# A change to a kernel

A Trainium2 kernel in raw Bass. Each change is traced through the code before it is run; then its result is given, and at the end why.

## The inputs

The reference program's inputs, by name, type and shape:

~~~text
x: float32 [8, 100, 512]
ctx_2048: float32 [8, 361, 512]
L0_attn_proj_in_w: float32 [512, 512]
L0_attn_proj_in_b: float32 [512]
L0_attn_proj_out_w: float32 [512, 512]
L0_attn_proj_out_b: float32 [512]
L0_attn_A: float32 [512, 16]
L0_attn_B_w: float32 [16, 512]
L0_attn_C_w: float32 [512, 16]
L0_attn_D_param: float32 [512]
L0_xattn_ln_w: float32 [512]
L0_xattn_ln_b: float32 [512]
L0_xattn_wq: float32 [2048, 512]
L0_xattn_wq_scale: float32 []
L0_xattn_q_in_scale: float32 [512]
L0_xattn_wqx: float32 [2048, 512]
L0_xattn_wqx_scale: float32 []
L0_xattn_qx_in_scale: float32 [512]
L0_xattn_wk: float32 [1024, 512]
L0_xattn_wk_scale: float32 []
L0_xattn_k_in_scale: float32 [512]
L0_xattn_wv: float32 [1024, 512]
L0_xattn_wv_scale: float32 []
L0_xattn_v_in_scale: float32 [512]
L0_xattn_w_kv_x: float32 [2048, 512]
L0_xattn_qln_w: float32 [128]
L0_xattn_qln_b: float32 [128]
L0_xattn_kln_w: float32 [128]
L0_xattn_kln_b: float32 [128]
L0_xattn_qxln_w: float32 [128]
L0_xattn_qxln_b: float32 [128]
L0_xattn_kxln_w: float32 [128]
L0_xattn_kxln_b: float32 [128]
L0_xattn_wproj: float32 [512, 4096]
L0_xattn_proj_w_scale: float32 []
L0_xattn_proj_in_scale: float32 []
L0_xattn_proj_smooth: float32 [4096]
L0_ffn_w1: float32 [2048, 512]
L0_ffn_b1: float32 [2048]
L0_ffn_w2: float32 [512, 2048]
L0_ffn_b2: float32 [512]
L1_attn_wq: float32 [512, 3072]
L1_attn_wkv_a: float32 [512, 192]
L1_attn_wkv_b: float32 [128, 4096]
L1_attn_wo: float32 [2048, 512]
L1_xattn_q_w: float32 [512, 512]
L1_xattn_q_b: float32 [512]
L1_xattn_k_w: float32 [512, 512]
L1_xattn_k_b: float32 [512]
L1_xattn_v_w: float32 [512, 512]
L1_xattn_v_b: float32 [512]
L1_xattn_k_img_w: float32 [512, 512]
L1_xattn_k_img_b: float32 [512]
L1_xattn_v_img_w: float32 [512, 512]
L1_xattn_v_img_b: float32 [512]
L1_xattn_o_w: float32 [512, 512]
L1_xattn_o_b: float32 [512]
L1_xattn_norm_q_w: float32 [512]
L1_xattn_norm_k_w: float32 [512]
L1_xattn_norm_k_img_w: float32 [512]
L1_ffn_w_gate_up: float32 [4096, 512]
L1_ffn_w_proj: float32 [512, 2048]
~~~

## The kernel

This version passes the check below. Parts that the changes do not touch are left out, as marked.

~~~python
import numpy as np
import concourse.bass as bass
from concourse import mybir
from contextlib import ExitStack
F32 = mybir.dt.float32
BF16 = mybir.dt.bfloat16
F32R = mybir.dt.float32r
I16 = mybir.dt.int16
ACT = mybir.ActivationFunctionType
ALU = mybir.AluOpType
AX_X = mybir.AxisListType.X
P = 128
B, T, D = 8, 100, 512
N = B * T
C = D // P
HALF = N // 2
TC = 361
S = 16
# ... lines 19 to 42 left out
def layer_norm(nc, core, tag, src, dst, eps, affine=None, fetch=None):
    QUARTER = N // 4
    with ExitStack() as ctx:
# ... lines 46 to 48 left out
        spare = ctx.enter_context(nc.sbuf_tensor(f"{tag}_spare", [P, 1], F32))
# ... lines 50 to 88 left out
        def _(dve):
            for i, tok in enumerate(quarters):
                dve.wait_ge(mean_ready, i + 1)
                dve.tensor_tensor(cen[:, :, tok], src[:, :, tok], spread(mean_ps[i]), ALU.subtract).then_inc(cen_ready, 1)
            for i, tok in enumerate(quarters):
                dve.wait_ge(std_ready, i + 1)
                dve.reciprocal(std[:, tok], std[:, tok]).then_inc(inv_ready, 1)
# ... lines 96 to 98 left out
def load_stage(nc, core, a):
    loaded = core.sem("loaded")
    with ExitStack() as ctx:
        block = ctx.enter_context(nc.Block())
        @block.sync
        def _(sp):
            sp.dma_start(core.X[:, :, :], a["x"]).then_inc(loaded, 16)
# ... lines 106 to 117 left out
def mixer_stage(nc, core, a):
    X = core.X
    with ExitStack() as ctx:
        def sb(name, shape, dt=F32):
            return ctx.enter_context(nc.sbuf_tensor(f"mix_{name}", shape, dt))
        w_in, w_out = sb("w_in", [P, C, D]), sb("w_out", [P, C, D])
# ... lines 124 to 146 left out
        def cols(h):
# ... lines 148 to 151 left out
        def _(sp):
            sp.dma_start(w_in[:, :, :], a["mix_w_in"]).then_inc(sem["w_in_in"], 16)
# ... lines 154 to 210 left out
        def _(act):
# ... lines 212 to 217 left out
            for h in range(2):
                act.wait_ge(sem["delta_mm"], h + 1)
                act.activation(d_abs[:, cols(h)], core.bank[4 + h][:, 0:HALF], ACT.Abs).then_inc(sem["delta_act"], 1)
# ... lines 221 to 225 left out
        def _(dve):
# ... lines 227 to 240 left out
            for h in range(2):
                dve.wait_ge(sem["delta_mm"], h + 1)
                dve.scalar_tensor_tensor(delta[:, cols(h)], core.bank[4 + h][:, 0:HALF], 0.0, d_abs[:, cols(h)],
                                         ALU.max, ALU.add).then_inc(sem["delta_ready"], 1)
            dve.wait_ge(sem["delta_ready"], 2)
            for n, (l, h) in enumerate(lag_groups):
# ... lines 247 to 251 left out
                dve.tensor_tensor(by_batch(to)[:, :, 0:m], by_batch(core.bank[n % 4][:, 0:HALF])[:, :, 0:m],
                                  by_batch(delta[:, cols(h)])[:, :, 0:m], ALU.mult).then_inc(sem["prod_ready"], 1)
            for h in range(2):
                dve.wait_ge(sem["state_mm"], h + 1)
                dve.tensor_copy(state[:, cols(h)], core.bank[4 + h][0:S, 0:HALF]).then_inc(sem["state_ready"], 1)
            for n, (c, h) in enumerate(groups):
                dve.wait_ge(sem["y_mm"], n + 1)
                dve.scalar_tensor_tensor(y[:, c, cols(h)], xp[:, c, cols(h)], core.param("D_param", c),
                                         core.bank[n % 4][:, 0:HALF], ALU.mult, ALU.add).then_inc(sem["y_ready"], 1)
            for n, (c, h) in enumerate(groups):
# ... lines 262 to 264 left out
                dve.scalar_tensor_tensor(res[:, n % 4, :], core.bank[n % 4][:, 0:HALF], core.param("proj_out_b", c),
                                         X[:, c, cols(h)], ALU.add, ALU.add).then_inc(sem["out_res"], 1)
        @block.gpsimd
        def _(pool):
            for n, (l, h) in enumerate(lag_groups):
# ... lines 270 to 275 left out
                out = by_batch(acc[:, cols(h)])[:, :, l * LAGS:T]
                pool.tensor_tensor(out, out, by_batch(prod[:, n % 4, :])[:, :, 0:m],
                                   ALU.add).then_inc(sem["acc_ready"], 1)
            for n, (c, h) in enumerate(groups):
                pool.wait_ge(sem["out_res"], n + 1)
                pool.tensor_tensor(X[:, c, cols(h)], X[:, c, cols(h)], res[:, n % 4, :],
                                   ALU.add).then_inc(sem["out_ready"], 1)
G = 8
KINDS = ("q_in", "k_in", "v_in", "qx_in")
KIND_COLS = (256, 128, 128, 256)
GW = sum(KIND_COLS)
# ... lines 287 to 291 left out
def quantise_inputs(nc, core, lno, xq):
    with ExitStack() as ctx:
        def sb(name, shape, dt=F32):
            return ctx.enter_context(nc.sbuf_tensor(f"qi_{name}", shape, dt))
# ... lines 296 to 298 left out
        S_ = {n: core.sem(f"qi_{n}") for n in ("recip_done", "scaled", "clip_done", "exponent", "magic", "summed", "rounded")}
# ... lines 300 to 310 left out
        def _(dve):
            for n, kind in enumerate(KINDS):
                dve.reciprocal(rscale[:, n, :], core.params[:, PARAM_AT[kind]:PARAM_AT[kind] + C]).then_inc(
                    S_["recip_done"], 1)
            for n in range(4):
# ... lines 316 to 326 left out
                dve.tensor_tensor(total[:, r], y[:, r], m[:, r], ALU.add).then_inc(S_["summed"], 1)
        @block.gpsimd
        def _(pool):
            for n in range(4):
                pool.wait_ge(S_["summed"], n + 1)
                pool.tensor_tensor(xq[:, n], total[:, n % 2], m[:, n % 2], ALU.subtract).then_inc(S_["rounded"], 1)
def quantised_attention_stage(nc, core, a):
    X, psum, ctxT = core.X, core.psum, core.ctx
    with ExitStack() as outer:
        xq = outer.enter_context(nc.sbuf_tensor("qa_xq", [P, 4, C, N], BF16))
        w_raw = outer.enter_context(nc.sbuf_tensor("qa_w_raw", [P, C, GW], F32))
        with ExitStack() as ctx:
            lno = ctx.enter_context(nc.sbuf_tensor("qa_lno", [P, C, N], F32))
            ctx_in, w0_in = nc.alloc_semaphore("context_in"), nc.alloc_semaphore("qa_w0_in")
            def fetch_context(sp):
                sp.dma_start(w_raw[:, :, :], a["qa_w"][0]).then_inc(w0_in, 16)
                for b in range(B):
                    sp.dma_start(ctxT[:, :, b * TC:(b + 1) * TC], a["context"][b]).then_inc(ctx_in, 16)
            layer_norm(nc, core, "ln_in", X, lno, 1e-5, ("ln_w", "ln_b"), fetch=fetch_context)
# ... lines 346 to 348 left out
        grouped_attention(nc, core, a, xq, w_raw, ctx_in, w0_in)
        core.held += [ctx_in, w0_in]
        core.release()
def grouped_attention(nc, core, a, xq, w_raw, ctx_in, w0_in):
    X, psum, ctxT = core.X, core.psum, core.ctx
    R2 = TILES[2][1]
    with ExitStack() as ctx:
        def sb(name, shape, dt=F32):
            return ctx.enter_context(nc.sbuf_tensor(f"qa_{name}", shape, dt))
# ... lines 358 to 364 stand in the diff
        st, mv, sd, nmr = sb("st", [P, 8, 6]), sb("mv", [P, 8, 2]), sb("sd", [P, 8]), sb("nmr", [P, 3])
        wsc, wsc2 = sb("wsc", [P, 5]), sb("wsc2", [P, 5])
        out_scale, spare = sb("out_scale", [P, 1]), sb("spare", [P, 1])
        mx, nm, sums, rsum = sb("mx", [T, 4]), sb("nm", [T, 4]), sb("sums", [T, 4]), sb("rsum", [T, 4])
        prob = sb("prob", [T, 2, TC + T])
# ... lines 370 to 379 stand in the diff
            "pt_out_act", "pt_out_dve", "o_mm", "o_read", "y_clip", "y_exp", "y_magic", "y_sum",
            "catq_ready", "proj_mm", "proj_out")}
        def pairs(engine, step):
            for s in range(2):
                for b in range(B):
                    step(s, s, b, B * s + b)
            with engine.Fori(1, G // 2) as pair:
                for s in range(2):
                    for b in range(B):
                        step(pair * 2 + s, s, b, pair * (2 * B) + (B * s + b))
        def early(n, than):
            return isinstance(n, int) and n < than
# ... lines 392 to 420 stand in the diff
            ident = core.ident
            def project_tokens(g, s, b, n):
                if b == 0:
                    pe.wait_ge(S_["w_lo"], g * C + C)
                if not early(n, 1):
                    pe.wait_ge(S_["tok_nrm"], n)
                at = 0
                for kind, width in enumerate(KIND_COLS):
                    for part in range(3):
                        for k in range(C):
                            mm = pe.matmul(psum[0:T, 2 + at // 512, at % 512:at % 512 + width],
                                           xq[:, kind, k, b * T:(b + 1) * T], w3[:, s, part, k, at:at + width],
                                           start=(part == 0 and k == 0), stop=(part == 2 and k == C - 1))
                    at += width
                mm.then_inc(S_["tok_mm"], 1)
            def project_context(g, s, b, n):
                if b == 0:
                    pe.wait_ge(S_["kv_in"], g * 16 + 16)
                if early(n, 1):
# ... lines 440 to 442 left out
                for i, (t0, rows) in enumerate(TILES):
                    for k in range(C):
                        mm = pe.matmul(psum[0:rows, i // 2, (i % 2) * 256:(i % 2) * 256 + 256],
                                       ctxT[:, k, b * TC + t0:b * TC + t0 + rows], kv_raw[:, s, k, :],
                                       start=(k == 0), stop=(k == C - 1))
                mm.then_inc(S_["ctx_mm"], 1)
# ... lines 449 to 457 left out
            def scores(n):
                pe.wait_ge(S_["tt_out"], n + 1)
                pe.wait_ge(S_["tx_out"], n + 1)
                if not early(n, 1):
# ... lines 462 to 466 left out
            def turn_probs(n):
                pe.wait_ge(S_["prob_ready"], n + 1)
                for i, (t0, rows) in enumerate(TILES):
                    for h in range(2):
                        at = (2 * i + h) % 4
                        pe.transpose(psum[0:rows, 6 + i // 2, at * T:(at + 1) * T],
# ... lines 473 to 477 left out
            def weigh_values(b, n):
                pe.wait_ge(S_["pt_out_act"], n + 1)
                pe.wait_ge(S_["pt_out_dve"], n + 1)
                pe.matmul(psum[:, 6, 0:2 * T], v[:, b % 2, :], pT[0:T, 6:8, :], start=True, stop=True)
                for i, (t0, rows) in enumerate(TILES):
# ... lines 483 to 499 stand in the diff
                    project_context(g, s, b, n)
                project_tokens(g, s, b, n)
                if not early(n, 1):
                    scores(n - 1)
# ... lines 504 to 521 stand in the diff
                act.wait_ge(S_["tx_mm"], n + 1)
                act.activation(kxT[:, :], psum[:, 5, 0:TC], ACT.Identity, scale=core.param("kxln_w"),
                               bias=core.param("kxln_b")).then_inc(S_["tx_out"], 1)
                act.wait_ge(S_["tt_mm"], n + 1)
                act.activation(qT[:, 0:2, :], psum[:, 7, 0:2 * T].rearrange("p (h t) -> p h t", t=T), ACT.Identity,
# ... lines 527 to 544 left out
            def step(g, s, b, n):
                if not early(n, 1):
# ... lines 547 to 560 left out
            turned_out(G * B - 1)
            exps(G * B - 1)
            probs_out(G * B - 1)
        @block.vector
        def _(dve):
            def split_w(g, slot, k):
                u = g * C + k
                if k == 0:
                    if early(g, 1):
                        dve.wait_ge(w0_in, 16)
                    else:
                        dve.wait_ge(S_["w_in"], g * 16)
                at = 0
                for kind, width in zip(KINDS, KIND_COLS):
                    last = dve.tensor_scalar(w_raw[:, k, at:at + width], w_raw[:, k, at:at + width],
                                             core.param(kind, k), None, ALU.mult)
                    at += width
                last.then_inc(S_["w_scaled"], 1)
                dve.wait_ge(S_["w_scaled"], u + 1)
                dve.tensor_copy(w3[:, slot, 0, k, :], w_raw[:, k, :]).then_inc(S_["w_hi"], 1)
                dve.wait_ge(S_["w_hi"], u + 1)
                dve.tensor_tensor(w_raw[:, k, :], w_raw[:, k, :], w3[:, slot, 0, k, :], ALU.subtract).then_inc(
# ... lines 583 to 601 stand in the diff
                for i, (bank, c0) in enumerate(token_at):
                    dve.bn_stats(st[0:T, 3 + i, :], psum[0:T, bank, c0:c0 + P]).then_inc(S_["tok_st"], 1)
                dve.wait_ge(S_["tok_st"], n * 5 + 5)
                dve.tensor_scalar(v[:, b % 2, :], psum[0:T, 2, 384:512], core.param("wv_scale")[0:T], None, ALU.mult)
                for i in range(5):
                    last = dve.bn_aggr(mv[0:T, 3 + i, :], st[0:T, 3 + i, :])
                last.then_inc(S_["tok_mv"], 1)
            def context_stats(n):
                dve.wait_ge(S_["ctx_mm"], n + 1)
# ... lines 611 to 619 left out
            def normalise_heads(n):
                dve.wait_ge(S_["sd_ready"], n + 1)
                dve.reciprocal(sd[:, :], sd[:, :]).then_inc(S_["recip_done"], 1)
# ... lines 623 to 627 left out
                for i, (bank, c0) in enumerate(token_at):
                    last = dve.tensor_scalar(nrm_t[:, i, :], psum[0:T, bank, c0:c0 + P], mv[0:T, 3 + i, 0:1],
                                             sd[0:T, 3 + i:4 + i], ALU.subtract, ALU.mult)
# ... lines 631 to 637 left out
            def normalise_probs(n):
                dve.wait_ge(S_["exp_done"], n + 1)
                dve.reciprocal(rsum[:, :], sums[:, :]).then_inc(S_["rsum_ready"], 1)
# ... lines 641 to 649 left out
                dve.tensor_copy(pT[0:T, 6:8, :], psum[0:T, 7, 2 * T:4 * T].rearrange("p (i t) -> p i t", t=T)).then_inc(
                    S_["pt_out_dve"], 1)
            def quantise(g, s, b, n):
                if b == 0:
                    dve.wait_ge(S_["rsm_ready"], g + 1)
# ... lines 655 to 660 stand in the diff
                dve.tensor_scalar(ym[:, :, :].bitcast(I16), yb[:, :, :].bitcast(I16), EXPONENT_BITS, None,
                                  ALU.bitwise_and).then_inc(S_["y_exp"], 1)
# ... lines 663 to 673 stand in the diff
                token_stats(b, n)
                if not early(n, 1):
                    maxima(n - 1)
                if not early(n, 1):
                    normalise_probs(n - 1)
                context_stats(n)
                if not early(n, 1):
# ... lines 681 to 694 stand in the diff
            for i, name in enumerate(names):
                dve.tensor_copy(wsc[:, i:i + 1], core.param(name)).then_inc(S_["scales"], 1)
            dve.wait_ge(S_["scales"], 5)
            dve.tensor_tensor(wsc2[:, :], wsc[:, :], wsc[:, :], ALU.mult).then_inc(S_["scales"], 1)
            dve.tensor_tensor(out_scale[:, :], core.param("proj_in_scale"), core.param("proj_w_scale"),
                              ALU.mult).then_inc(S_["scales"], 1)
            dve.memset(mv[:, :, :], 0.0).then_inc(S_["scales"], 1)
            dve.wait_ge(S_["scales"], 8)
            pairs(dve, step)
            last = G * B - 1
# ... lines 705 to 743 stand in the diff
FC = F // P
def split_activations(nc, core, tag, parts):
    with ExitStack() as ctx:
        hi = core.sem(f"{tag}_hi")
        block = ctx.enter_context(nc.Block())
        @block.scalar
        def _(act):
            for c in range(C):
                act.activation(parts[:, 0, c, :], core.X[:, c, :], ACT.Copy).then_inc(hi, 1)
        @block.vector
        def _(dve):
            for c in range(C):
                dve.wait_ge(hi, c + 1)
                dve.tensor_tensor(parts[:, 1, c, :], core.X[:, c, :], parts[:, 0, c, :], ALU.subtract)
# ... lines 758 to 763 left out
def split_and_measure(nc, core, parts, raws, raw_in, half):
    with ExitStack() as ctx:
        def sb(name, shape, dt=F32):
            return ctx.enter_context(nc.sbuf_tensor(f"tf_{name}", shape, dt))
# ... lines 768 to 770 left out
        S_ = {n: core.sem(f"tf_{n}") for n in (
            "hi", "mag_ready", "totalled", "all_sum", "scale_ready")}
        block = ctx.enter_context(nc.Block())
        @block.scalar
        def _(act):
            for c in range(C):
                act.activation(parts[:, 0, c, :], core.X[:, c, :], ACT.Copy).then_inc(S_["hi"], 1)
# ... lines 778 to 794 left out
        def _(dve):
            for c in range(C):
                dve.wait_ge(S_["hi"], c + 1)
                dve.tensor_tensor(parts[:, 1, c, :], core.X[:, c, :], parts[:, 0, c, :], ALU.subtract)
            n = 0
            for i, raw in enumerate(raws):
# ... lines 801 to 804 left out
                dve.tensor_scalar(scale[:, i:i + 1], core.bank[i][:, 0:1], 1.0 / (D * F), 1e-8, ALU.mult,
# ... lines 806 to 809 left out
def ternary_feed_forward(nc, core, parts, raws, half):
    X, psum = core.X, core.psum
    LEAD = 3
    with ExitStack() as ctx:
        def sb(name, shape, dt=F32):
            return ctx.enter_context(nc.sbuf_tensor(f"tff_{name}", shape, dt))
        w_up, w_down = sb("w_up", [P, C, F], F32R), sb("w_down", [P, FC, D], F32R)
        low_up, low_down = sb("low_up", [P, C, P], BF16), sb("low_down", [P, D], BF16)
        hid = sb("hid", [P, 2, HALF])
        h2 = sb("h2", [P, 2, 2, HALF], F32R)
        S_ = {n: core.sem(f"tff_{n}") for n in (
            "low_ready", "w_ready", "h_mm", "hid_ready", "hi_ready", "h2_ready", "y_all", "y_out")}
# ... lines 822 to 829 left out
        def cols(j):
            return slice(j * P, (j + 1) * P) if isinstance(j, int) else bass.ds(j * P, P)
        def at(t, j):
            return t[:, j] if isinstance(j, int) else t[:, bass.ds(j, 1)].rearrange("p j o -> p (j o)")
        block = ctx.enter_context(nc.Block())
        @block.tensor
        def _(pe):
            def hidden(half_at, j):
                if half_at == 0:
                    pe.wait_ge(S_["w_ready"], j + 1)
                for k in range(C):
                    for part in range(2):
                        mm = pe.matmul(psum[:, 4 + j % 2, 0:HALF], w_up[:, k, j * P:(j + 1) * P],
                                       parts[:, part, k, half_at * HALF:(half_at + 1) * HALF],
                                       start=(part == 0 and k == 0), stop=(part == 1 and k == C - 1))
                mm.then_inc(S_["h_mm"], 1)
            def down(half_at, j):
                pe.wait_ge(S_["h2_ready"], half_at * FC + j + 1)
                for c in range(C):
                    for part in range(2):
# ... lines 850 to 873 left out
        def _(dve):
            def ternary(j):
# ... lines 876 to 878 left out
                dve.tensor_scalar(low_down[:, :], at(raws[1], j), half[:, 3:4], None, ALU.is_lt).then_inc(S_["low_ready"], 1)
# ... lines 880 to 882 left out
                dve.scalar_tensor_tensor(at(w_down, j), at(raws[1], j), half[:, 2:3], low_down[:, :],
                                         ALU.is_gt, ALU.subtract).then_inc(S_["w_ready"], 1)
            for j in range(LEAD):
                ternary(j)
            for half_at in range(2):
                def chunk(j, m, r, ahead):
                    dve.wait_ge(S_["hi_ready"], m + 1)
                    dve.tensor_tensor(h2[:, r, 1, :], hid[:, r, :], h2[:, r, 0, :], ALU.subtract).then_inc(S_["h2_ready"], 1)
# ... lines 891 to 895 left out
                for c in range(C):
                    dve.scalar_tensor_tensor(X[:, c, tok], psum[:, c, 0:HALF], core.param("b2", c), X[:, c, tok],
                                             ALU.add, ALU.add).then_inc(S_["y_out"], 1)
# ... lines 899 to 908 left out
def gated_feed_forward(nc, core, parts, w, w_in):
    X, psum = core.X, core.psum
    with ExitStack() as ctx:
        def sb(name, shape, dt=F32):
            return ctx.enter_context(nc.sbuf_tensor(f"gf_{name}", shape, dt))
# ... lines 914 to 918 left out
        S_ = {n: core.sem(f"gf_{n}") for n in (
            "zeroed", "h_mm", "gate_ready", "hid_ready", "hi_ready", "h2_ready",
            "y_all", "y_out", "sq_ready", "ssq_ready", "ssq_mm", "rms_ready", "inv_ready", "scaled_ready")}
        block = ctx.enter_context(nc.Block())
        @block.tensor
        def _(pe):
            def hidden(half, j):
                if half == 0 and j % 4 == 0:
                    pe.wait_ge(w_in[j // 4], 16)
# ... lines 928 to 971 left out
        def _(dve):
            dve.memset(ssq[:, :, :], 0.0).then_inc(S_["zeroed"], 1)
            for half in range(2):
                with dve.Fori(0, FC // 2) as i:
                    for r in range(2):
# ... lines 977 to 982 left out
                        dve.tensor_tensor(h2[:, r, 1, :], hid[:, r, :], h2[:, r, 0, :], ALU.subtract).then_inc(S_["h2_ready"], 1)
# ... lines 984 to 986 left out
                dve.reciprocal(rms[:, half, :], rms[:, half, :]).then_inc(S_["inv_ready"], 1)
                dve.wait_ge(S_["inv_ready"], half + 1)
                for c in range(C):
# ... lines 990 to 992 left out
                    dve.tensor_tensor(X[:, c, tok], X[:, c, tok], scaled[:, c % 2, :], ALU.add).then_inc(S_["y_out"], 1)
        @block.gpsimd
        def _(pool):
# ... lines 996 to 998 left out
            for half in range(2):
                base = half * FC
                with pool.Fori(0, FC // 2) as i:
                    for r in range(2):
# ... lines 1003 to 1006 left out
                        pool.tensor_tensor(ssq[:, half, :], ssq[:, half, :], sq[:, r, :],
                                           ALU.add).then_inc(S_["ssq_ready"], 1)
# ... lines 1009 to 1021 left out
NOPE, ROPE, LORA, HEADS = 128, 64, 128, 16
# ... lines 1023 to 1025 left out
def latent_attention_stage(nc, core, a, Y, made, scratch, stored):
# ... lines 1027 to 1032 left out
    X, psum = core.X, core.psum
# ... lines 1034 to 1046 left out
    with ExitStack() as ctx:
        def sb(name, shape, dt=F32):
            return ctx.enter_context(nc.sbuf_tensor(f"la_{name}", shape, dt))
# ... lines 1050 to 1065 left out
        S_ = {n: core.sem(f"la_{n}") for n in (
            "wa_in", "tables_in", "wq_in", "wkv_in", "wo_in", "lat_mm", "lat_out", "krot_ready", "masks",
            "unit_mm", "act", "dve", "swap_ready", "s_mm", "max_done", "nm_ready", "exp_done", "rsum_ready",
            "prob_ready", "pt_mm", "pt_out", "o_mm", "o_out", "proj_mm", "proj_out", "copied",
            "gw_ready", "mag_ready", "sign_ready", "sum_mm", "scale_ready", "big_ready", "big_scale", "what_ready",
            "diff_ready", "made_ready")}
        block = ctx.enter_context(nc.Block())
        def cols(h):
# ... lines 1074 to 1081 left out
        def _(sp):
            def load_gated(g, x):
                sp.wait_ge(S_["gw_ready"], g * 4 + x + 1)
                sp.dma_start(raw[:, x % 2], a["gf_w"][bass.ds(g, 1), x].rearrange("g p u o -> p (g u) o")).then_inc(
# ... lines 1086 to 1090 left out
            with sp.Fori(0, QUADS) as g:
# ... lines 1092 to 1094 left out
                sp.dma_start(w_q[:, :, :], a["la_q"][bass.ds(g, 1)].rearrange("g p c o -> p (g c) o")).then_inc(S_["wq_in"], 16)
                sp.dma_start(w_kv[:, :], a["la_kv"][bass.ds(g, 1)].rearrange("g p o -> p (g o)")).then_inc(S_["wkv_in"], 16)
                load_gated(g, 2)
                load_gated(g, 3)
                sp.wait_ge(S_["proj_mm"], g * 2 * C + 1)
                sp.dma_start(w_o[:, :, :], a["la_o"][bass.ds(g, 1)].rearrange("g p c o -> p (g c) o")).then_inc(S_["wo_in"], 16)
        @block.tensor
        def _(pe):
# ... lines 1103 to 1133 left out
            with pe.Fori(0, QUADS) as g:
                pe.wait_ge(S_["wq_in"], 16 * g + 16)
                pe.wait_ge(S_["wkv_in"], 16 * g + 16)
                for q, (kind, i, h) in enumerate(units):
# ... lines 1138 to 1141 left out
                    if kind in ("q", "rot"):
                        at = i * NOPE if kind == "q" else 4 * NOPE + i * P
# ... lines 1144 to 1156 left out
                    if q in sum_after:
                        x, y = sum_after[q]
                        if (x, y) == (0, 0):
                            pe.wait_ge(S_["proj_out"], g * 2 * C + 2)
# ... lines 1161 to 1182 left out
                for i in range(2 * C):
                    c, h = i // 2, i % 2
                    pe.wait_ge(S_["proj_out"], g * 2 * C + i + 1)
# ... lines 1186 to 1188 left out
                    mm.then_inc(S_["proj_mm"], 1)
# ... lines 1190 to 1192 left out
        def _(act):
# ... lines 1194 to 1208 left out
            for h in range(2):
                act.wait_ge(S_["lat_mm"], h + 1)
                act.activation(lat[:, cols(h)], psum[:, h, 0:HALF], ACT.Copy).then_inc(S_["lat_out"], 1)
# ... lines 1212 to 1215 left out
            act.activation(spare[:, 1:2], core.eps[1.0], ACT.Copy).then_inc(S_["proj_mm"], 1)
            act.activation(spare[:, 3:4], core.eps[1.0], ACT.Copy).then_inc(S_["gw_ready"], 2)
            act.activation(Y[:, :, :], X[:, :, :], ACT.Copy).then_inc(S_["copied"], 1)
# ... lines 1219 to 1235 left out
        def _(dve):
# ... lines 1237 to 1280 left out
            for h in range(2):
                for j in range(2):
                    rows = slice(j * ROPE, (j + 1) * ROPE)
                    dve.tensor_tensor(k_rot[rows, j, cols(h)], by_cos[rows, h, :], by_sin[rows, h, :],
                                      ALU.add).then_inc(S_["krot_ready"], 1)
# ... lines 1286 to 1294 left out
            dve.memset(mx[:, 0, 1:2], 0.0).then_inc(S_["proj_out"], 2)
# ... lines 1296 to 1298 left out
            with dve.Fori(0, QUADS) as g:
                for q, (kind, i, h) in enumerate(units):
# ... lines 1301 to 1310 left out
                    elif kind == "swap":
                        dve.wait_ge(S_["dve"], unit_out(g, ("rot", i, h)))
                        dve.tensor_tensor(q_rot[:, i, cols(h)], by_cos[:, i, :], psum[:, q % RING, 0:HALF],
                                          ALU.add).then_inc(S_["dve"], 1)
# ... lines 1315 to 1322 left out
                for b in range(B):
# ... lines 1324 to 1327 left out
                    dve.reciprocal(rsum[:, r, :], sums[:, r, :]).then_inc(S_["rsum_ready"], 1)
# ... lines 1329 to 1334 left out
                for i in range(2 * C):
                    c, h = i // 2, i % 2
                    dve.wait_ge(S_["proj_mm"], g * 2 * C + i + 2)
                    dve.tensor_tensor(Y[:, c, cols(h)], Y[:, c, cols(h)], psum[:, 6 + i % 2, 0:HALF],
                                      ALU.add).then_inc(S_["proj_out"], 1)
# ... lines 1340 to 1345 left out
        def _(pool):
            def through(g, x):
# ... lines 1348 to 1350 left out
                pool.tensor_tensor(diff[:, :, :], what[:, r], gw[:, r], ALU.subtract).then_inc(S_["diff_ready"], 1)
                pool.wait_ge(S_["diff_ready"], j + 3)
                pool.tensor_tensor(made[:, r], gw[:, r], diff[:, :, :], ALU.add).then_inc(S_["made_ready"], 1)
            pool.memset(diff[:, 0, 0:1], 0.0).then_inc(S_["diff_ready"], 2)
            pool.memset(diff[:, 0, 1:2], 0.0).then_inc(S_["made_ready"], 2)
            def quad(g):
# ... lines 1357 to 1368 left out
HD = 32
IT_SCALE = float(1.0 / np.sqrt(np.float32(HD)))
def image_text_stage(nc, core, a):
    X = core.X
    with ExitStack() as outer:
# ... lines 1374 to 1377 left out
        with nc.sbuf_tensor("it_context", [P, C, B * TC], F32) as ctxT:
# ... lines 1379 to 1383 left out
def image_text_projections(nc, core, a, qn, kT, v, row, ctxT):
    X, psum = core.X, core.psum
    with ExitStack() as ctx:
        def sb(name, shape, dt=F32):
            return ctx.enter_context(nc.sbuf_tensor(f"itp_{name}", shape, dt))
        w = [sb(f"w{i}", [P, C, D]) for i in range(3)]
        sq, rms = sb("sq", [P, C, HALF]), sb("rms", [P, 2, HALF])
        S_ = {n: core.sem(f"itp_{n}") for n in ("w_q", "w_ki", "w_kt", "w_vi", "w_vt", "kq_mm", "kq_out", "sq_ready", "sq_summed",
                                                "ssq_mm", "rms_ready", "inv_ready", "normed", "v_mm", "v_out")}
# ... lines 1393 to 1396 left out
        def root(act, n):
# ... lines 1398 to 1400 left out
            act.activation(rms[:, n % 2, 0:width(groups[n])], psum[:, 4 + n % 2, 0:width(groups[n])], ACT.Sqrt,
                           scale=1.0 / D, bias=core.eps[1e-6]).then_inc(S_["rms_ready"], 1)
# ... lines 1403 to 1492 left out
        def _(dve):
            for n, g in enumerate(groups):
                dve.wait_ge(S_["sq_ready"], n + 1)
                for i, terms in enumerate((2, 1)):
# ... lines 1497 to 1499 left out
                    dve.tensor_tensor(into, into, other, ALU.add).then_inc(S_["sq_summed"], 1)
                dve.wait_ge(S_["rms_ready"], n + 1)
                r = rms[:, n % 2, 0:width(g)]
                dve.reciprocal(r, r).then_inc(S_["inv_ready"], 1)
# ... lines 1504 to 1511 left out
def image_text_attention(nc, core, a, qn, kT, v, row, oT):
    X, psum = core.X, core.psum
    PAIRS = HEADS // 2
    R2 = TILES[2][1]
    with ExitStack() as ctx:
        def sb(name, shape, dt=F32):
            return ctx.enter_context(nc.sbuf_tensor(f"it_{name}", shape, dt))
# ... lines 1519 to 1526 left out
        S_ = {n: core.sem(f"it_{n}") for n in (
            "wo_in", "last_in", "vb_ready", "q_ready", "s_mm", "max_done", "nm_ready", "exp_done", "pt_mm",
            "pt_act", "pt_dve", "o_mm", "rs_ready", "o_parts", "o_out", "ot_mm", "ot_out", "proj_mm", "proj_out")}
# ... lines 1530 to 1548 left out
        def _(pe):
# ... lines 1550 to 1560 left out
            def weigh(b, p):
# ... lines 1562 to 1568 left out
                for j in range(2):
                    h = 2 * p + j
                    cols = slice(h * HD, (h + 1) * HD)
# ... lines 1572 to 1617 left out
            for i in range(2 * C):
                c, h = i // 2, i % 2
                if i >= 4:
                    pe.wait_ge(S_["proj_out"], i - 3)
# ... lines 1622 to 1624 left out
                mm.then_inc(S_["proj_mm"], 1)
        @block.scalar
        def _(act):
            def exps(b, s, p):
                n, r = b * PAIRS + p, p % 2
                act.wait_ge(S_["nm_ready"], n + 1)
                for j in range(2):
                    for seg, (x0, x1) in enumerate(((0, IMG), (IMG, TC))):
                        at, h = 2 * seg + j, 2 * p + j
# ... lines 1634 to 1648 left out
        def _(dve):
# ... lines 1650 to 1704 left out
            for i in range(2 * C):
                c, h = i // 2, i % 2
                dve.wait_ge(S_["proj_mm"], i + 1)
                xs = X[:, c, h * HALF:(h + 1) * HALF]
# ... lines 1709 to 1726 left out
def build(nc, a, stages="ABCDEF"):
    with ExitStack() as ctx:
        core = Core(nc)
        core.psum = ctx.enter_context(nc.psum_tensor("psum", [P, 8, 512], F32))
        core.bank = [core.psum[:, i, :] for i in range(8)]
        def sb(name, shape, dt=F32):
            return ctx.enter_context(nc.sbuf_tensor(name, shape, dt))
        core.X = sb("X", [P, C, N])
        core.params = sb("params", [P, NPARAM])
        core.ident, core.avg = sb("ident", [P, P]), sb("avg", [P, P])
        core.ones = sb("ones", [P, P])
        core.same64 = sb("same64", [P, P], BF16)
        consts = sb("consts", [P, 5])
        core.eps = {1e-5: consts[:, 0:1], 1e-6: consts[:, 1:2], 1.0: consts[:, 2:3],
                    float(np.finfo(np.float32).eps): consts[:, 3:4], -1.0: consts[:, 4:5]}
        core.param = lambda name, c=0: core.params[:, PARAM_AT[name] + c:PARAM_AT[name] + c + 1]
# ... lines 1743 to 1750 left out
        if "B" in stages:
            with nc.sbuf_tensor("context", [P, C, B * TC], F32) as core.ctx:
# ... lines 1753 to 1772 left out
        if "D" in stages:
            with nc.sbuf_tensor("residual", [P, C, N], F32) as Y, \
                    nc.sbuf_tensor("gf_made", [P, 2, 3, D], F32R) as made:
# ... lines 1776 to 1785 left out
        if "F" in stages:
            with nc.sbuf_tensor("gf_w", [P, FC, 3, D], F32R) as w:
                w_in = [nc.alloc_semaphore(f"gf_w_in{i}") for i in range(4)]
# ... lines 1789 to 1832 left out
def lay_out(i):
    i = {k: np.asarray(v) for k, v in i.items()}
    l0, l1 = "L0_xattn_", "L1_xattn_"
    src = dict(proj_in_b="L0_attn_proj_in_b", proj_out_b="L0_attn_proj_out_b", D_param="L0_attn_D_param",
# ... lines 1837 to 1842 left out
               smooth=l0 + "proj_smooth", b1="L0_ffn_b1", b2="L0_ffn_b2", q_b=l1 + "q_b", k_b=l1 + "k_b",
# ... lines 1844 to 1846 left out
    for name in PARAM_WIDTHS:
        cols = columns(i[src[name]])
        if name == "smooth":
            cols = cols.reshape(P, 2, 8, 2).transpose(0, 2, 1, 3).reshape(P, 32)
# ... lines 1851 to 1853 left out
    return dict(
# ... lines 1855 to 1869 left out
        qa_w=repeat_first(group_major([(i[l0 + "wq"], 256), (i[l0 + "wk"], 128), (i[l0 + "wv"], 128), (i[l0 + "wqx"], 256)])),
        qa_kv=repeat_first(group_major([(i[l0 + "w_kv_x"][:1024], 128), (i[l0 + "w_kv_x"][1024:], 128)])),
        qa_o=repeat_first(i[l0 + "wproj"].T.reshape(2, 8, 2, P, D).transpose(1, 3, 0, 2, 4).reshape(8, P, 4, D)),
# ... lines 1873 to 1886 left out
~~~

## The check

Each version is built for the chip and then run in the instruction-level simulator with its race detector on. The run must end, and the outputs must be finite and agree with the reference within bounds. A version can fail by a data race, a semaphore race, a deadlock, NaN or inf, wrong values, a read of memory that it has not written, or a refusal by the build. The simulator fills memory that was never written with NaN and refuses most reads of bytes that still belong to an earlier tile.

## Change 1, to the kernel above

~~~diff
--- before.py
+++ after.py
@@ -358,7 +358,7 @@
         kv_raw = sb("kv_raw", [P, 2, C, 256])
         o_raw, smooth = sb("o_raw", [P, 4, D]), sb("smooth", [P, 4])
         w3 = sb("w3", [P, 2, 3, C, GW], BF16)
-        o3 = sb("o3", [P, 2, 3, 4, D], BF16)
+        o2 = sb("o2", [P, 2, 4, D], F32R)
         qT, kT, kxT = sb("qT", [P, 4, T]), sb("kT", [P, T]), sb("kxT", [P, TC])
         v, vx = sb("v", [T, 2, P]), sb("vx", [P, 2, 3, P])
         nrm_x, nrm_t = sb("nrm_x", [P, 3, P]), sb("nrm_t", [T, 5, P])
@@ -370,10 +370,11 @@
         pT = sb("pT", [P, 8, T])
         rsm = sb("rsm", [P, 2, 4])
         yf, yt = sb("yf", [P, 4, T]), sb("yt", [P, 4, T])
-        yb, ym, catq = sb("yb", [P, 4, T], BF16), sb("ym", [P, 4, T], BF16), sb("catq", [P, 4, T], BF16)
+        yb, ym = sb("yb", [P, 4, T], BF16), sb("ym", [P, 4, T], BF16)
+        catq = sb("catq", [P, 2, 4, HALF], F32R)
         S_ = {n: core.sem(f"qa_{n}") for n in (
             "w_in", "kv_in", "o_in", "sm_in", "scales",
-            "w_scaled", "w_hi", "w_rest", "w_mid", "w_lo", "o_hi", "o_rest", "o_mid", "o_lo", "rsm_ready",
+            "w_scaled", "w_hi", "w_rest", "w_mid", "w_lo", "o_hi", "o_lo", "rsm_ready",
             "ctx_mm", "tok_mm", "tok_st", "tok_mv", "ctx_st", "stats_ready", "sd_ready", "recip_done",
             "rs_ready", "tok_rs", "ctx_nrm", "tok_nrm", "tt_mm", "tt_out", "tx_mm", "tx_out",
             "s_mm", "max_done", "nm_ready", "exp_done", "rsum_ready", "prob_ready", "pt_mm",
@@ -392,29 +393,33 @@
         block = ctx.enter_context(nc.Block())
         @block.sync
         def _(sp):
-            def load(g, slot, first=False):
-                def at(name):
-                    return a[name][g] if isinstance(g, int) else a[name][bass.ds(g, 1)].rearrange("g p c o -> p (g c) o")
-                if not first:
-                    sp.wait_ge(S_["w_lo"], g * C)
-                    sp.dma_start(w_raw[:, :, :], at("qa_w")).then_inc(S_["w_in"], 16)
-                if not first:
-                    sp.wait_ge(S_["ctx_mm"], 1 if early(g, 2) else g * B - B)
-                sp.dma_start(kv_raw[:, slot], at("qa_kv")).then_inc(S_["kv_in"], 16)
-                if not first:
-                    sp.wait_ge(S_["o_lo"], g * 4)
-                sp.dma_start(o_raw[:, :, :], at("qa_o")).then_inc(S_["o_in"], 16)
-                if not first:
+            def at(name, g):
+                return a[name][g] if isinstance(g, int) else a[name][bass.ds(g, 1)].rearrange("g p c o -> p (g c) o")
+            def load_smooth(g):
+                if not early(g, 1):
                     sp.wait_ge(S_["rsm_ready"], g * 1)
                 sm = a["qa_smooth"][g] if isinstance(g, int) else a["qa_smooth"][bass.ds(g, 1)].rearrange(
                     "g p c -> p (g c)")
                 sp.dma_start(smooth[:, :], sm).then_inc(S_["sm_in"], 16)
-            load(0, 0, first=True)
+            def load(g, slot):
+                sp.wait_ge(S_["w_lo"], g * C + C)
+                sp.dma_start(w_raw[:, :, :], at("qa_w", g + 1)).then_inc(S_["w_in"], 16)
+                if not early(g, 1):
+                    sp.wait_ge(S_["o_lo"], g * 4)
+                sp.dma_start(o_raw[:, :, :], at("qa_o", g)).then_inc(S_["o_in"], 16)
+                if early(g, 1):
+                    sp.wait_ge(S_["ctx_mm"], 1)
+                else:
+                    sp.wait_ge(S_["ctx_mm"], g * B)
+                sp.dma_start(kv_raw[:, 1 - slot], at("qa_kv", g + 1)).then_inc(S_["kv_in"], 16)
+                load_smooth(g + 1)
+            sp.dma_start(kv_raw[:, 0], at("qa_kv", 0)).then_inc(S_["kv_in"], 16)
+            load_smooth(0)
+            load(0, 0)
             load(1, 1)
-            load(2, 0)
             with sp.Fori(1, G // 2) as pair:
+                load(pair * 2, 0)
                 load(pair * 2 + 1, 1)
-                load(pair * 2 + 2, 0)
             sp.wait_ge(S_["kv_in"], 16 * (G + 1))
         @block.tensor
         def _(pe):
@@ -483,17 +488,17 @@
                     mm = pe.matmul(psum[:, 6, 2 * T:4 * T], vx[0:rows, b % 2, i, :], pT[0:rows, 2 * i:2 * i + 2, :],
                                    start=(i == 0), stop=(i == 2))
                 mm.then_inc(S_["o_mm"], 1)
-            def project_out(g, s, b, n):
-                if b == 0:
-                    pe.wait_ge(S_["o_lo"], g * 4 + 4)
-                pe.wait_ge(S_["catq_ready"], n + 1)
-                if not early(n, 1):
-                    pe.wait_ge(S_["proj_out"], n)
-                for c in range(C):
-                    for part in range(3):
-                        for j in range(4):
-                            mm = pe.matmul(psum[:, 4, c * T:(c + 1) * T], o3[:, s, part, j, c * P:(c + 1) * P],
-                                           catq[:, j, :], start=(part == 0 and j == 0), stop=(part == 2 and j == 3))
+            def project_out(g, quad, c, u):
+                if quad == 0:
+                    pe.wait_ge(S_["o_lo"], g * 4 + c + 1)
+                if c == 0:
+                    pe.wait_ge(S_["catq_ready"], u + 4)
+                if not early(u, 1):
+                    pe.wait_ge(S_["proj_out"], u)
+                for j in range(4):
+                    for part in range(2):
+                        mm = pe.matmul(psum[:, 4, 0:HALF], o2[:, part, j, c * P:(c + 1) * P], catq[:, quad, j, :],
+                                       start=(part == 0 and j == 0), stop=(part == 1 and j == 3))
                 mm.then_inc(S_["proj_mm"], 1)
             def step(g, s, b, n):
                 if early(n, 1):
@@ -504,18 +509,20 @@
                     project_context(g, s, b, n)
                 if not early(n, 1):
                     turn_probs(n - 1)
-                if not early(n, 2):
-                    project_out(*before(g, s, b, n, 2))
+                if not early(n, OUT_LAG):
+                    project_out(*out_chunk(g, b, n))
                 if not early(n, 1):
                     weigh_values((b - 1) % 2, n - 1)
                 turn(n)
             pairs(pe, step)
             last = G * B - 1
             scores(last)
-            project_out(G - 1, 1, B - 2, last - 1)
+            for c in (2, 3):
+                project_out(G - 1, 0, c, last + 1 - B + c)
             turn_probs(last)
             weigh_values((B - 1) % 2, last)
-            project_out(G - 1, 1, B - 1, last)
+            for c in range(C):
+                project_out(G - 1, 1, c, last - 3 + c)
         @block.scalar
         def _(act):
             def turned_out(n):
@@ -583,19 +590,15 @@
                     S_["w_rest"], 1)
                 dve.wait_ge(S_["w_rest"], u + 1)
                 dve.tensor_copy(w3[:, slot, 1, k, :], w_raw[:, k, :]).then_inc(S_["w_mid"], 1)
-            def split_o(g, slot, j):
-                u = g * 4 + j
-                if j == 0:
+            def split_o(g, c):
+                if c == 0:
                     dve.wait_ge(S_["o_in"], g * 16 + 16)
-                dve.tensor_copy(o3[:, slot, 0, j, :], o_raw[:, j, :]).then_inc(S_["o_hi"], 1)
-                dve.wait_ge(S_["o_hi"], u + 1)
-                dve.tensor_tensor(o_raw[:, j, :], o_raw[:, j, :], o3[:, slot, 0, j, :], ALU.subtract).then_inc(
-                    S_["o_rest"], 1)
-                dve.wait_ge(S_["o_rest"], u + 1)
-                dve.tensor_copy(o3[:, slot, 1, j, :], o_raw[:, j, :]).then_inc(S_["o_mid"], 1)
-                if j == 0:
-                    dve.wait_ge(S_["sm_in"], g * 16 + 16)
-                    dve.reciprocal(rsm[:, slot, :], smooth[:, :]).then_inc(S_["rsm_ready"], 1)
+                if not early(g, 1):
+                    dve.wait_ge(S_["proj_mm"], (g - 1) * B + 5 + c)
+                dve.tensor_copy(o2[:, 0, :, c * P:(c + 1) * P], o_raw[:, :, c * P:(c + 1) * P]).then_inc(S_["o_hi"], 1)
+            def smooth_root(g, slot):
+                dve.wait_ge(S_["sm_in"], g * 16 + 16)
+                dve.reciprocal(rsm[:, slot, :], smooth[:, :]).then_inc(S_["rsm_ready"], 1)
             token_at = [(2, 0), (2, P), (2, 2 * P), (3, 0), (3, P)]
             def token_stats(b, n):
                 dve.wait_ge(S_["tok_mm"], n + 1)
@@ -655,6 +658,8 @@
                 dve.wait_ge(S_["o_mm"], n + 1)
                 dve.tensor_tensor(yf[:, :, :], psum[:, 6, 0:4 * T].rearrange("p (j t) -> p j t", t=T),
                                   rsm[:, s, :].unsqueeze(2).broadcast_to([P, 4, T]), ALU.mult).then_inc(S_["o_read"], 1)
+                if not early(n, 1):
+                    dve.wait_ge(S_["catq_ready"], n)
                 dve.wait_ge(S_["o_read"], n + 1)
                 dve.tensor_scalar(yb[:, :, :], yf[:, :, :], FP8_MAX, -FP8_MAX, ALU.min, ALU.max).then_inc(S_["y_clip"], 1)
                 dve.wait_ge(S_["y_clip"], n + 1)
@@ -663,11 +668,11 @@
                 dve.wait_ge(S_["y_exp"], n + 1)
                 dve.tensor_scalar(ym[:, :, :], ym[:, :, :], FP8_MIN_NORMAL, ROUND, ALU.max, ALU.mult).then_inc(
                     S_["y_magic"], 1)
-            def add_out(b, n):
-                dve.wait_ge(S_["proj_mm"], n + 1)
-                xs = X[:, :, b * T:(b + 1) * T]
-                dve.scalar_tensor_tensor(xs, psum[:, 4, 0:4 * T].rearrange("p (c t) -> p c t", t=T), out_scale[:, :],
-                                         xs, ALU.mult, ALU.add).then_inc(S_["proj_out"], 1)
+            def add_out(quad, c, u):
+                dve.wait_ge(S_["proj_mm"], u + 1)
+                xs = X[:, c, quad * HALF:(quad + 1) * HALF]
+                dve.scalar_tensor_tensor(xs, psum[:, 4, 0:HALF], out_scale[:, :], xs, ALU.mult, ALU.add).then_inc(
+                    S_["proj_out"], 1)
             def step(g, s, b, n):
                 if not early(n, 2):
                     quantise(*before(g, s, b, n, 2))
@@ -681,14 +686,16 @@
                     probs_out(n - 1)
                 normalise_heads(n)
                 if early(n, 1):
-                    for j in range(4):
-                        split_o(0, 0, j)
-                if not early(n, 2):
-                    add_out((b - 2) % B, n - 2)
+                    smooth_root(0, 0)
+                if not early(n, OUT_LAG):
+                    _, quad, c, u = out_chunk(g, b, n)
+                    add_out(quad, c, u)
                 if b < C:
                     split_w(g + 1, 1 - s, b)
-                else:
-                    split_o(g + 1, 1 - s, b - C)
+                if C <= b:
+                    split_o(g, b - C)
+                if b == B - 1:
+                    smooth_root(g + 1, 1 - s)
             for k in range(C):
                 split_w(0, 0, k)
             names = ("wq_scale", "wq_scale", "wk_scale", "wqx_scale", "wqx_scale")
@@ -705,39 +712,51 @@
             quantise(G - 1, 1, B - 2, last - 1)
             maxima(last)
             normalise_probs(last)
-            add_out(B - 2, last - 1)
+            for c in (2, 3):
+                add_out(0, c, last + 1 - B + c)
             probs_out(last)
             quantise(G - 1, 1, B - 1, last)
-            add_out(B - 1, last)
+            for c in range(C):
+                add_out(1, c, last - 3 + c)
         @block.gpsimd
         def _(pool):
             def low_w(g, slot, k):
                 pool.wait_ge(S_["w_mid"], g * C + k + 1)
                 pool.tensor_tensor(w3[:, slot, 2, k, :], w_raw[:, k, :], w3[:, slot, 1, k, :], ALU.subtract).then_inc(
                     S_["w_lo"], 1)
-            def low_o(g, slot, j):
-                pool.wait_ge(S_["o_mid"], g * 4 + j + 1)
-                pool.tensor_tensor(o3[:, slot, 2, j, :], o_raw[:, j, :], o3[:, slot, 1, j, :], ALU.subtract).then_inc(
-                    S_["o_lo"], 1)
-            def round_off(n):
+            def low_o(g, c):
+                cols = slice(c * P, (c + 1) * P)
+                pool.wait_ge(S_["o_hi"], g * 4 + c + 1)
+                pool.tensor_tensor(o2[:, 1, :, cols], o_raw[:, :, cols], o2[:, 0, :, cols],
+                                   ALU.subtract).then_inc(S_["o_lo"], 1)
+            def round_off(b, n):
                 pool.wait_ge(S_["y_magic"], n + 1)
                 pool.tensor_tensor(yt[:, :, :], yb[:, :, :], ym[:, :, :], ALU.add).then_inc(S_["y_sum"], 1)
+                if not early(n, B):
+                    pool.wait_ge(S_["proj_mm"], n - b % 4 - 4)
                 pool.wait_ge(S_["y_sum"], n + 1)
-                pool.tensor_tensor(catq[:, :, :], yt[:, :, :], ym[:, :, :], ALU.subtract).then_inc(S_["catq_ready"], 1)
+                pool.tensor_tensor(catq[:, b // 4, :, (b % 4) * T:(b % 4 + 1) * T], yt[:, :, :], ym[:, :, :],
+                                   ALU.subtract).then_inc(S_["catq_ready"], 1)
             def step(g, s, b, n):
                 if not early(n, 2):
-                    round_off(n - 2)
+                    round_off((b - 2) % B, n - 2)
                 if b < C:
                     low_w(g + 1, 1 - s, b)
                 else:
-                    low_o(g + 1, 1 - s, b - C)
+                    low_o(g, b - C)
             for k in range(C):
                 low_w(0, 0, k)
-            for j in range(4):
-                low_o(0, 0, j)
             pairs(pool, step)
-            round_off(G * B - 2)
-            round_off(G * B - 1)
+            round_off(B - 2, G * B - 2)
+            round_off(B - 1, G * B - 1)
+OUT_LAG = 6
+def out_chunk(g, b, n):
+    c = (b + 2) % 4
+    if b < 2:
+        return g - 1, 0, c, n - OUT_LAG
+    if b < OUT_LAG:
+        return g - 1, 1, c, n - OUT_LAG
+    return g, 0, c, n - OUT_LAG
 def before(g, s, b, n, lag):
     return (g, s, b - lag, n - lag) if b >= lag else (g - 1, 1 - s, b - lag + B, n - lag)
 F = 2048
~~~

### Trace

1. The diff by hunk.
 - Buffers: o3 (bf16, three parts, two slots) becomes o2 [P,2,4,D] F32R with one slot. catq becomes [P,2,4,HALF] F32R.
 - Semaphores: o_rest and o_mid go.
 - SP: `load(g, slot)` now fetches w, kv and smooth for g+1 and o for g.
 - PE: `project_out` works on one half of the tokens and one column chunk, 400 wide, in bank 4. The tail is rewritten.
 - DVE: split_o by columns, smooth_root, a catq_ready wait in quantise, and add_out by chunk.
 - Pool: low_o by columns, and round_off into a catq quarter with a proj_mm wait.
 - New: OUT_LAG=6 and `out_chunk`.

2. Space. o3 was 2·3·4·512·2 = 24576 B and o2 is 16384 B. catq goes from 800 to 12800 B. Net +3808 B.
 Large residents: X 12800, context 46208, xq 25600, w_raw 12288, kv_raw 8192, o_raw 8192, w3 36864, o2 16384, qT/kT/kxT 3444, v/vx 4096, nrm 4096, pT 3200, yf/yt 3200, yb/ym 1600, catq 12800, prob 3688. These sum to 202652.
 ident, avg, ones and same64 add 1792, making 204444. The small tiles add several hundred bytes. The width of params is left out. The Trainium skill's SBUF page gives about 208 KiB usable, 212992 B. The margin is roughly 7 KB, so space is unlikely to fail.

3. Operands. The matmul takes F32R on both sides: `o2[:, part, j, c*P:(c+1)*P]` is 128 columns and `catq[:, quad, j, :]` is 400 columns. The output is 400 fp32 = 1600 B, inside one 2048 B bank. Pool reads and writes only SBUF (o_raw, o2, yt, ym, catq), so the PSUM page's ban on GpSimd is respected. F32R written by Pool and by DVE already occurs with `made` and `h2`. Start is set at part 0, j 0 only, and bank 4 was already covered over 0:400.

4. `out_chunk` by hand.
 - n=6 (g=0, b=6): b is not below 6, so g=0, quad 0, c=(8)%4=0, u=0.
 - n=7: c=1, u=1.
 - n=8 (g=1, b=0): g−1=0, quad 0, c=2, u=2. b=1 gives c=3, u=3.
 - b=2..5: quad 1, c=0..3, u=4..7.
 - n=63: g=7, quad 0, c=1, u=57.
 - Tail: `last + 1 - B + c` is 58 and 59, then `last - 3 + c` is 60..63. All 64 chunks occur once, in the same order on PE and DVE.

5. Is catq complete when read? The c=0 wait is `catq_ready, u + 4`. For group g quad 0, u=8g and 8g+4 means tokens b=0..3. For quad 1, u=8g+4 and the value is 8g+8. Pool makes round_off(3) in step b=5 and PE wants it at b=6. Pool makes b=7 in step b=1 of the next group and PE wants it at b=2. Each quarter `(b % 4) * T` is written, so all 400 columns exist.

6. Can Pool overwrite catq too early? The wait is `proj_mm, n - b % 4 - 4` for n≥8. n=8 gives 4, which is all quad 0 of group 0. n=12 gives 8, all quad 1. n=62 gives 62−2−4=56. round_off(8) sits in Pool step 10, and proj_mm 4 comes from PE step 9. round_off(12) is in step 14, and proj_mm 8 is from PE step 13. No cycle.

7. o2 has one slot, so is it overwritten while read? split_o(g,c) waits `(g - 1) * B + 5 + c`. The last reader of column c is u=8(g−1)+4+c, whose completion makes the count exactly that. For g=1, c=0 the wait is 5: u=4 runs at n=10 and the split is at n=12. For c=3 the wait is 8: u=7 runs at n=13 and the split is at n=15.
 Pool's low part follows o_hi, hence the same wait. PE needs `o_lo, g*4+c+1` at quad 0: low_o(g,0) is in step b=4 and its use at b=6, low_o(g,3) in b=7 and its use in b=1 of the next group. Quad 1 follows quad 0 on PE. The overwrite is excluded.

8. o_raw: DMA o(g) waits o_lo ≥ 4g. Pool's read is last, after o_hi, so both readers are done. split_o(g) waits o_in 16(g+1), and SP has issued g+1 of them.

9. SP order. load(0): w_lo ≥4 comes from the prologue, then w(1) and o(0), then ctx_mm ≥1 and kv(1) into slot 1, then rsm_ready ≥1 and smooth(1). smooth_root(0) runs in DVE step 0 before split_w(1), and w(1) precedes that SP wait, so nothing circles.
 load(1): w_lo ≥8 (steps 0..3), o_lo ≥4 (steps 4..7), ctx_mm ≥8, kv(2) into slot 0, rsm_ready ≥2 at step 7. load(2): w_lo ≥12 comes from group 1. The split at step 16 needs w_in 48, issued by load(2) after step 11.
 load(7) fetches index 8, the repeated group the old loop also fetched. Final counts: kv_in 9·16=144, w_in 128, sm_in 144, and smooth_root(8) waits 144. All are reachable. The kv_in increments of kv(1) and kv(2) are gated as before, by ctx_mm ≥1 and ≥8.

10. rsm slots: smooth_root(g+1, 1−s) is at b=7. That slot's last reader, group g−1's b=7, was quantised at b=1, and DVE waited on its o_read. quantise at b=0 waits rsm_ready g+1. Ordered.

11. The removed wait: PE no longer waits for catq_ready n−1 at step n. Does weigh_values(n−1) overwrite bank 6 before quantise(n−2) reads it? weigh_values waits `pt_out_dve`, which DVE raises in probs_out(n−1), after quantise(n−2) and its own wait on o_read. Ordered without the old wait.
 Does DVE overwrite yb and ym while Pool reads? quantise(n) now waits catq_ready ≥ n before yb, so Pool's subtract n−1 is finished. yt is covered too: the next Pool add waits y_magic, which follows that wait.

12. For n=2..5 neither engine runs a projection, so DVE loses its proj_mm wait. v slot reuse still has quantise's `o_mm` wait, and w3 has `tok_mm` in token_stats. Bank 4 has proj_out ≥ u on PE and proj_mm ≥ u+1 on DVE. Some scores and turn lines are left out, but steps 0 and 1 already ran without the removed waits.

13. Tail. PE u=59 waits proj_out 59, given by add_out(58) after normalise_probs(63), which needs only scores(63), already issued. u=60 waits catq_ready 64. Pool reaches it after quantise(63), which needs o_mm 64 from weigh_values(63), issued earlier. add_out(60..63) then follow. It ends.

14. Values: hi plus low F32R parts of the weight times a coarse fp8-grid catq keep precision. X columns `quad*HALF` match b//4, and out_scale is unchanged.

15. Forecast: the riskiest access is the single-slot o2 rewrite during the next group, closed by `(g - 1) * B + 5 + c`. No fault was found. The residual risk is in left-out waits, the F32R split and space.

Verdict before the run: it passes the check (chance of passing: 85 in 100).

### Result

The version passed the check. It also gave the right result on a Trainium2 chip.

## Why change 1 passed

A near version failed with a data race:

~~~text
RaceCondition: Single-core race (core 0)
WRITE(qa_yb) without proper synchronization with prior op READ(qa_yb) which is Pool instruction #48, but this WRITE is only synchronized with Pool instructions through #45.
Prior Instruction I-7753 :  PL TensorTensor wait:S[qa_y_magic]>=1 out=[dt.float32@qa_yt_set:[[400, 128], [1, 400]]] in=[dt.bfloat16@qa_yb_set:[[400, 128], [1, 400]], dt.bfloat16@qa_ym_set:[[400, 128], [1, 400]]] op=AluOpType.add  update:S[qa_y_sum]++1
[cut]
~~~

From that version to this one:

~~~diff
--- before.py
+++ after.py
@@ -659,4 +659,6 @@
                 dve.tensor_tensor(yf[:, :, :], psum[:, 6, 0:4 * T].rearrange("p (j t) -> p j t", t=T),
                                   rsm[:, s, :].unsqueeze(2).broadcast_to([P, 4, T]), ALU.mult).then_inc(S_["o_read"], 1)
+                if not early(n, 1):
+                    dve.wait_ge(S_["catq_ready"], n)
                 dve.wait_ge(S_["o_read"], n + 1)
                 dve.tensor_scalar(yb[:, :, :], yf[:, :, :], FP8_MAX, -FP8_MAX, ALU.min, ALU.max).then_inc(S_["y_clip"], 1)
~~~

The place most easily broken is the reuse of `yb` and `ym`. Pool reads `yb` in the add of `round_off` and `ym` in both of its operations, while DVE rewrites both for the next token in `quantise`.

In the old kernel, the projection ordered this indirectly. `add_out` for token n-2 waited `proj_mm` n-1, and PE had first waited `catq_ready` n-1. DVE therefore knew that Pool had finished token n-2 before it quantised token n-1.

After the change, the projection lags by `OUT_LAG`. Steps 2 to 5 have no `add_out`, and the `add_out` of chunk u proves at most that tokens 0 to u+3 are finished, while the next `quantise` after it is of token u+5, which needs token u+4 finished.

The added `dve.wait_ge(S_["catq_ready"], n)`, placed before the `yb` write, restores the order. It covers Pool's subtract for token n-1 and, through Pool's `y_sum` wait, the add before it.

The near version lacks only those two lines. Its message names a write of `qa_yb` against Pool #48, the add that waits `qa_y_magic` >= 1, which is `round_off` of token 0. The write is likely the clip of token 1, since the message does not print it. The rule comes from the message: a write must be ordered after an earlier read on another engine, and here it was ordered only through Pool #45. The near version on a chip: not run.

The trace in hindsight. The forecast was right. Step 11 decided it: "quantise(n) now waits catq_ready ≥ n before yb, so Pool's subtract n−1 is finished". It did not say that the old order came through `proj_mm`, but step 12 noted that "DVE loses its proj_mm wait" for n=2..5. The recount agrees on +3808 B, the 204444 B sum, the 64 chunks in order, `proj_mm` 4, 8 and 56, and final counts 144, 128 and 144. Steps 2 and 12 left doubts: the width of params and small tiles, and the partly left-out scores and turn lines. The F32R doubt in step 15 was also open. The build accepted the space and the operands, the simulator found no race in the whole kernel, and the values held there and on the chip.

To carry over. When a consumer is made to lag further or work in larger chunks, check whether its wait was also the indirect guard on reuse of an upstream single buffer, here `yb` and `ym` between DVE and Pool, and find the line that replaces it.
